# A change to a kernel

A Trainium2 kernel in Tile for eight cores. Each change is traced through the code before it is run; then its result is given, and at the end why.

## The inputs

From the reference program:

~~~python
kernel_name = 'mk_decoder_postln_d1_seqx_r4_0be323'
~~~

The reference program's inputs, by name, type and shape, before any split over the cores:

~~~text
x: bfloat16 [16, 256, 256]
ctx_1024: bfloat16 [16, 256, 256]
L0_attn_A: bfloat16 [256]
L0_attn_B: bfloat16 [256, 256]
L0_attn_W: bfloat16 [256, 256]
L0_attn_b: bfloat16 [256]
L0_xattn_Wq: bfloat16 [256, 256]
L0_xattn_bq: bfloat16 [256]
L0_xattn_Wk: bfloat16 [256, 256]
L0_xattn_bk: bfloat16 [256]
L0_xattn_Wv: bfloat16 [256, 256]
L0_xattn_bv: bfloat16 [256]
L0_xattn_Wo: bfloat16 [256, 256]
L0_xattn_bo: bfloat16 [256]
L0_ffn_router_w1: bfloat16 [256, 128]
L0_ffn_router_w2: bfloat16 [128, 16]
L0_ffn_w1: bfloat16 [16, 256, 512]
L0_ffn_w2: bfloat16 [16, 256, 512]
L0_ffn_w3: bfloat16 [16, 512, 256]
~~~

## The kernel

This version passes the check below.

~~~python
import numpy as np
import ml_dtypes
from contextlib import ExitStack
from types import SimpleNamespace
import concourse.bass as bass
from concourse import mybir
F32 = mybir.dt.float32
BF16 = mybir.dt.bfloat16
I32 = mybir.dt.int32
ACT = mybir.ActivationFunctionType
ALU = mybir.AluOpType
PSUM = bass.MemoryType.PSUM
WIN = 50
QW = 178
NPM = 5
def input_shard_spec():
    ax = ("core_a", "core_b", "hbm")
    return {"x": (ax, None, None), "ctx_1024": (ax, None, None)}
def _consts():
    pos = np.arange(256, dtype=np.float64)
    inv = 1.0 / 10000.0 ** (np.arange(0, 16, 2) / 16.0)
    fr = pos[None, :] * np.concatenate([inv, inv])[:, None]
    sgn = np.where(np.arange(16) < 8, -1.0, 1.0)[:, None]
    cos, sin = np.cos(fr), np.sin(fr) * sgn
    tabq = np.tile(np.concatenate([cos, sin], 0) / 4.0, (4, 1))
    tabkc = np.tile(cos, (8, 1))
    tabks = np.tile(sin, (8, 1))
    k = np.arange(128)[:, None]
    q = np.arange(256)[None, :]
    m0 = (np.abs(q - k) <= WIN).astype(np.float64)
    m1 = (np.abs(q - k - 128) <= WIN).astype(np.float64)
    ex = np.zeros((128, 2, 128))
    for hf in range(2):
        for j in range(4):
            for i in range(32):
                ex[(hf * 4 + j) * 16 + i % 16, hf, j * 32 + i] = 1
    iota = np.tile(np.arange(256)[None, :], (128, 1))
    parts = [np.eye(128), tabq, tabkc, tabks, m0, m1, ex.reshape(128, 256), iota]
    return np.concatenate(parts, 1).astype(ml_dtypes.bfloat16)
def _body(kx, safe):
    with ExitStack() as st:
        tc, nc, ins, out = kx.tc, kx.tc.nc, kx.ins, kx.out
        cb, cf, ti = kx.cb, kx.cf, kx.ti
        PE, DVE, SC, GP = nc.tensor, nc.vector, nc.scalar, nc.gpsimd
        cp = st.enter_context(tc.tile_pool(name="cp", bufs=1))
        wp = st.enter_context(tc.tile_pool(name="wp", bufs=1))
        rp = st.enter_context(tc.tile_pool(name="rp", bufs=2))
        psB = st.enter_context(tc.tile_pool(name="psB", bufs=2, space=PSUM))
        psC = st.enter_context(tc.tile_pool(name="psC", bufs=1, space=PSUM))
        est = ExitStack()
        ps = SimpleNamespace(E=est.enter_context(tc.tile_pool(name="psE", bufs=4, space=PSUM, reuse_waits="tile")))
        def pA2():
            return ps.A.tile([128, 1024], F32, tag="A", name="psA2")
        def pA(dt=F32):
            if ps.E is None:
                v = pA2()[:, 0:512]
            else:
                v = ps.E.tile([128, 512], F32, tag="E", name="psE1")[:]
            return v if dt == F32 else v.bitcast(BF16)
        def pB(dt=F32):
            t = psB.tile([128, 512], F32, tag="B", name="psB1")
            return t[:] if dt == F32 else t[:].bitcast(BF16)
        cd = psC.tile([128, 1024], F32, name="cd")
        def pD(dt=F32):
            v = cd[:, 512:1024]
            return v if dt == F32 else v.bitcast(BF16)
        cbt = cp.tile([128, 1920], BF16, name="cbt")
        def shared(tag, nm, kb=4):
            return cp.tile([128, kb * 512], BF16, tag=tag, name=nm)
        s5 = shared("S5", "xcn")
        xn = s5[:, 0:1024].rearrange("p (a b) -> p a b", a=4)
        cn = s5[:, 1024:2048].rearrange("p (a b) -> p a b", a=4)
        wn = {}
        s1 = shared("S1", "wn1")
        s3 = shared("S3", "wn2")
        s2 = shared("S2", "wtr")
        s4 = shared("S4", "xcT")
        s6 = shared("S6", "vaug")
        s7 = shared("S7", "kqcat", 9)
        def part(t, i, a=2):
            return t[:, i * 512:(i + 1) * 512].rearrange("p (a b) -> p a b", a=a)
        for i, n in enumerate(("L0_attn_B", "L0_attn_W", "L0_xattn_Wq", "L0_xattn_Wk")):
            wn[n] = part(s1, i)
        for i, n in enumerate(("L0_xattn_Wv", "L0_xattn_Wo")):
            wn[n] = part(s3, i)
        rows = cp.tile([1, 6, 256], BF16, name="rows")
        cft = cp.tile([128, 130], F32, name="cft")
        tit = cp.tile([64, 128], I32, name="tit")
        rw1 = cp.tile([128, 2, 128], BF16, name="rw1")
        rw2 = cp.tile([128, 16], BF16, name="rw2")
        def wload(eng, n):
            eng.dma_start(out=wn[n], in_=ins[n][:, :].rearrange("(j p) f -> p j f", p=128))
        def xload(b):
            nc.sync.dma_start(out=xn[:, 2 * b:2 * b + 2, :], in_=ins["x"][b].rearrange("(h p) d -> p h d", p=128))
        xload(0)
        nc.scalar.dma_start(out=cbt[:, 0:128], in_=cb[:, 0:128])
        wload(nc.sync, "L0_attn_B")
        nc.scalar.dma_start(out=cn, in_=ins["ctx_1024"][:, :, :].rearrange("b (h p) d -> p (b h) d", p=128))
        for i, n in enumerate(("L0_attn_A", "L0_xattn_bk", "L0_attn_b", "L0_xattn_bq", "L0_xattn_bv", "L0_xattn_bo")):
            nc.gpsimd.dma_start(out=rows[0:1, i, :], in_=ins[n][:].rearrange("(o d) -> o d", o=1))
        wload(nc.sync, "L0_attn_W")
        xload(1)
        wload(nc.scalar, "L0_xattn_Wk")
        wload(nc.sync, "L0_xattn_Wq")
        nc.scalar.dma_start(out=cbt[:, 128:], in_=cb[:, 128:])
        wload(nc.sync, "L0_xattn_Wv")
        nc.sync.dma_start(out=cft[:], in_=cf[:, :])
        wload(nc.sync, "L0_xattn_Wo")
        nc.sync.dma_start(out=rw1[:], in_=ins["L0_ffn_router_w1"][:, :].rearrange("(j p) f -> p j f", p=128))
        nc.sync.dma_start(out=rw2[:], in_=ins["L0_ffn_router_w2"][:, :])
        nc.sync.dma_start(out=tit[:], in_=ti[:, :])
        wg = []
        for g in range(4):
            wt = wp.tile([128, 12288], BF16, name=f"wt{g}")
            v = (wt[:, 0:4096].rearrange("p (e j f) -> p e j f", e=4, j=2),
                 wt[:, 4096:8192].rearrange("p (e j f) -> p e j f", e=4, j=2),
                 wt[:, 8192:12288].rearrange("p (e j f) -> p e j f", e=4, j=4))
            wg.append(v)
            for t, n in zip(v, ("L0_ffn_w1", "L0_ffn_w2", "L0_ffn_w3")):
                nc.sync.dma_start(out=t, in_=ins[n][g * 4:(g + 1) * 4].rearrange("e (j p) f -> p e j f", p=128))
        o = 128
        ident = cbt[:, 0:128]
        tabq = cbt[:, o:o + 256]; o += 256
        tabkc = cbt[:, o:o + 256]; o += 256
        tabks = cbt[:, o:o + 256]; o += 256
        mask = cbt[:, o:o + 512]; o += 512
        expand = cbt[:, o:o + 256]; o += 256
        iota = cbt[:, o:o + 256]
        identf = cft[:, 0:128]
        ones = cp.tile([1, 256], BF16, name="ones")
        DVE.memset(ones[:], 1.0)
        onec = cp.tile([128, 1], BF16, name="onec")
        DVE.memset(onec[:], 1.0)
        mhalf = cp.tile([128, 2], F32, name="mhalf")
        DVE.memset(mhalf[:], -0.5)
        vaug = s6[:].rearrange("p (a h i) -> p a h i", a=4, i=32)
        DVE.memset(vaug[:, :, :, 16:17], 1.0)
        rw2f = cp.tile([128, 32], F32, name="rw2f")
        DVE.memset(rw2f[:], 0.0)
        nb = cp.tile([64, 2], F32, name="nb")
        DVE.memset(nb[:], 0.0)
        pms = []
        def warm(n):
            wz = pms[0][:, 0:512]
            for _ in range(n):
                PE.matmul(cd[:, 0:512], wz[:, 0:128], wz, start=True, stop=True)
        for i in range(NPM):
            pm = cp.tile([128, 1336], BF16, name=f"pm{i}")
            pms.append(pm)
            if i == 0:
                DVE.memset(pm[:, 0:512], 0.0)
            DVE.memset(pm[:].rearrange("p (u x) -> p u x", u=2)[:, :, QW:334], 0.0)
        xT = s4[:, 0:1024].rearrange("p (a b) -> p a b", a=2)
        cT = s4[:, 1024:2048].rearrange("p (a b) -> p a b", a=2)
        def tr_act(src, dst, b, cpy, pool=None):
            p = (pool or pA)(BF16)
            for d in range(2):
                for t in range(2):
                    PE.transpose(p[:, d * 256 + t * 128:d * 256 + (t + 1) * 128], src[:, b * 2 + t, d * 128:(d + 1) * 128], ident)
            cpy(dst[:, :, b * 256:(b + 1) * 256], p[:, 0:512].rearrange("p (d t) -> p d t", d=2))
        def tr_w(n):
            p = pA(BF16)
            for k in range(2):
                for j in range(2):
                    PE.transpose(p[:, k * 256 + j * 128:k * 256 + (j + 1) * 128], wn[n][:, j, k * 128:(k + 1) * 128], ident)
            return p[:, 0:512]
        flat = lambda t: t.rearrange("p a b -> p (a b)")
        BT = part(s2, 0)
        WT = part(s2, 1)
        cols = cp.tile([128, 10], F32, name="cols")
        bperm = cp.tile([1, 16, 32], BF16, name="bperm")
        bks = cp.tile([1, 16, 16], BF16, name="bks")
        def acols():
            pcol = pD()
            PE.matmul(pcol[:, 0:1], rows[:, 0, 0:128], ones[0:1, 0:1], start=True, stop=True)
            PE.matmul(pcol[:, 1:2], rows[:, 0, 128:256], ones[0:1, 0:1], start=True, stop=True)
            DVE.tensor_copy(cols[:, 0:2], pcol[:, 0:2])
        hT = cp.tile([128, 2, 512], BF16, name="hT")
        def ssm_u(b):
            cs = slice(b * 256, (b + 1) * 256)
            pu = pB()
            for n in range(2):
                for k in range(2):
                    PE.matmul(pu[:, n * 256:(n + 1) * 256], BT[:, k, n * 128:(n + 1) * 128], xT[:, k, cs], start=(k == 0), stop=(k == 1))
            return pu
        def scan(b, pu, ns=(0, 1)):
            cs = slice(b * 256, (b + 1) * 256)
            for n in ns:
                DVE.tensor_tensor_scan(hT[:, n, cs], cols[:, n:n + 1].broadcast_to([128, 256]),
                                       pu[:, n * 256:(n + 1) * 256], 0.0, ALU.mult, ALU.add)
        def rstd_of(mv, nm):
            ve = rp.tile([128, 2], F32, name="ve" + nm, tag="ve")
            r = rp.tile([128, 2], F32, name="rstd" + nm, tag="rstd")
            GP.tensor_scalar(ve[:], mv[:, :, 1], 1e-5, None, ALU.add)
            GP.tensor_tensor(r[:], ve[:], mhalf[:], ALU.pow)
            return r
        x1t = cp.tile([128, 1024], F32, tag="S8", name="x1")
        x1 = x1t[:].rearrange("p (a b) -> p a b", a=4)
        x1T = cp.tile([128, 2, 512], BF16, name="x1T")
        def ln1_a(b):
            py = pB()
            for h in range(2):
                t = 2 * b + h
                pys = py[:, h * 256:(h + 1) * 256]
                PE.matmul(pys, ones[0:1, 0:128], rows[0:1, 2, :], start=(h == 0), stop=False, skip_group_check=True)
                PE.matmul(pys, ident, xn[:, t, :], start=False, stop=False, skip_group_check=True)
            return py
        def ln1_b(b, py):
            mv = rp.tile([128, 2, 2], F32, name="mv1", tag="mv")
            for n in range(2):
                for h in range(2):
                    t = 2 * b + h
                    PE.matmul(py[:, h * 256:(h + 1) * 256], hT[:, n, t * 128:(t + 1) * 128], WT[:, n, :], start=False, stop=(n == 1), skip_group_check=True)
            for h in range(2):
                bs = rp.tile([128, 6], F32, name="bs", tag="bs", bufs=4)
                DVE.bn_stats(bs[:], py[:, h * 256:(h + 1) * 256])
                DVE.bn_aggr(mv[:, h, :], bs[:])
            return py, mv, rstd_of(mv, "1")
        def ln1_x(b, py, mv, r):
            for h in range(2):
                DVE.tensor_scalar(x1[:, 2 * b + h, :], py[:, h * 256:(h + 1) * 256], mv[:, h, 0:1], r[:, h:h + 1], ALU.subtract, ALU.mult)
        def ln1_c(b):
            pt = pB()
            for h in range(2):
                for d in range(2):
                    PE.transpose(pt[:, d * 256 + h * 128:d * 256 + (h + 1) * 128], x1[:, 2 * b + h, d * 128:(d + 1) * 128], identf)
            SC.copy(x1T[:, :, b * 256:(b + 1) * 256], pt.rearrange("p (d t) -> p d t", d=2))
        wkA = s2[:, 1024:1536].rearrange("p (k h i) -> p k h i", k=2, i=16)
        wkB = s2[:, 1536:2048].rearrange("p (k h i) -> p k h i", k=2, i=16)
        wq = cp.tile([128, 2, 16, 32], BF16, name="wq")
        wvT = part(s3, 2)
        woT = part(s3, 3)
        kr = cp.tile([128, 2, 512], BF16, name="kr")
        kcat = s7[:, 0:2048].rearrange("p (a b) -> p a b", a=4)
        qcat = s7[:, 2048:4096].rearrange("p (a b) -> p a b", a=4)
        def prep_k():
            hv = lambda i: rows[:, i, :].rearrange("o (h i) -> o h i", i=16)
            GP.tensor_copy(bks[:, :, 0:8], hv(1)[:, :, 8:16])
            GP.tensor_copy(bks[:, :, 8:16], hv(1)[:, :, 0:8])
            GP.tensor_copy(bperm[:, :, 0:16], hv(3))
            GP.tensor_copy(bperm[:, :, 16:24], hv(3)[:, :, 8:16])
            GP.tensor_copy(bperm[:, :, 24:32], hv(3)[:, :, 0:8])
            srcs = [bperm[:].rearrange("o h i -> o (h i)")[:, g * 128:(g + 1) * 128] for g in range(4)]
            srcs += [rows[:, 1, 0:128], rows[:, 1, 128:256]]
            srcs += [bks[:].rearrange("o h i -> o (h i)")[:, g * 128:(g + 1) * 128] for g in range(2)]
            return srcs
        def kqcols(srcs):
            pc = pD()
            for i, s in enumerate(srcs):
                PE.matmul(pc[:, i:i + 1], s, ones[0:1, 0:1], start=True, stop=True)
            DVE.tensor_copy(cols[:, 2:10], pc[:, 0:8])
        def prep_wk():
            pv = tr_w("L0_xattn_Wk").rearrange("p (k h i) -> p k h i", k=2, i=16)
            SC.copy(wkA, pv)
            SC.copy(wkB[:, :, :, 0:8], pv[:, :, :, 8:16])
            SC.copy(wkB[:, :, :, 8:16], pv[:, :, :, 0:8])
        def prep_q():
            pv = tr_w("L0_xattn_Wq").rearrange("p (k h i) -> p k h i", k=2, i=16)
            SC.copy(wq[:, :, :, 0:16], pv)
            SC.copy(wq[:, :, :, 16:24], pv[:, :, :, 8:16])
            SC.copy(wq[:, :, :, 24:32], pv[:, :, :, 0:8])
        def kproj(b, m):
            cs = slice(b * 256, (b + 1) * 256)
            p = pB() if b else pA()
            for i, wk in enumerate((wkA, wkB)):
                for k in range(2):
                    PE.matmul(p[:, i * 256:(i + 1) * 256], wk[:, k].rearrange("p h i -> p (h i)")[:, m * 128:(m + 1) * 128], cT[:, k, cs], start=(k == 0), stop=(k == 1))
            return p
        def kstt(b, m, p):
            cs = slice(b * 256, (b + 1) * 256)
            t1 = rp.tile([128, 256], BF16, name="t1", tag="t1")
            t2 = rp.tile([128, 256], BF16, name="t2", tag="t2")
            DVE.scalar_tensor_tensor(t1[:], p[:, 0:256], cols[:, 6 + m:7 + m], tabkc, ALU.add, ALU.mult)
            DVE.scalar_tensor_tensor(t2[:], p[:, 256:512], cols[:, 8 + m:9 + m], tabks, ALU.add, ALU.mult)
            DVE.tensor_tensor(kr[:, m, cs], t1[:], t2[:], ALU.add)
        def kexp(b, gg):
            cs = slice(b * 256, (b + 1) * 256)
            p = pB() if b else pA()
            for i in range(2):
                PE.matmul(p[:, i * 256:(i + 1) * 256], expand[:, i * 128:(i + 1) * 128], kr[:, gg, cs], start=True, stop=True)
            SC.copy(kcat[:, gg * 2:gg * 2 + 2, cs], p.rearrange("p (g t) -> p g t", g=2))
        def vproj(b):
            p = pB() if b else pA()
            for h in range(2):
                t = 2 * b + h
                ps = p[:, h * 256:(h + 1) * 256]
                for k in range(2):
                    PE.matmul(ps, cT[:, k, t * 128:(t + 1) * 128], wvT[:, k, :], start=(k == 0), stop=False)
                PE.matmul(ps, ones[0:1, 0:128], rows[0:1, 4, :], start=False, stop=True)
            SC.copy(vaug[:, 2 * b:2 * b + 2, :, 0:16], p.rearrange("p (t h i) -> p t h i", t=2, i=16))
        def qproj(b, gg):
            cs = slice(b * 256, (b + 1) * 256)
            p = pB()
            for i in range(2):
                g = gg * 2 + i
                for k in range(2):
                    PE.matmul(p[:, i * 256:(i + 1) * 256], wq[:, k, g * 4:(g + 1) * 4, :].rearrange("p h i -> p (h i)"), x1T[:, k, cs], start=(k == 0), stop=(k == 1))
            return p
        def qstt(b, gg, p):
            cs = slice(b * 256, (b + 1) * 256)
            for i in range(2):
                g = gg * 2 + i
                DVE.scalar_tensor_tensor(qcat[:, g, cs], p[:, i * 256:(i + 1) * 256], cols[:, 2 + g:3 + g], tabq, ALU.add, ALU.mult)
        attnT = cp.tile([128, 2, 512], BF16, name="attnT")
        pmi = [0]
        mband = bass.AP(tensor=mask.tensor, offset=mask.offset, ap=[mask.ap[0], [0, 2], [334, 2], [1, QW]])
        recs = cp.tile([128, 4, 16], F32, name="recs")
        mneg = cp.tile([128, 512], BF16, name="mneg")
        GP.tensor_scalar(mneg[:], mask, -1.0, 1e9, ALU.add, ALU.mult)
        mnegb = bass.AP(tensor=mneg[:].tensor, offset=mneg[:].offset, ap=[mneg[:].ap[0], [334, 2], [1, QW]])
        if safe:
            mbias = cp.tile([128, 512], F32, name="mbias")
            DVE.tensor_scalar(mbias[:], mask, -1.0, 1e9, ALU.add, ALU.mult)
        def safe_pm(b, i):
            pm = pms[pmi[0] % NPM]
            pmi[0] += 1
            c = b * 256
            for u in range(2):
                j = (i % 2) * 2 + u
                r = slice(32 * j, 32 * j + 32)
                for qt in range(2):
                    S = pA()
                    PE.matmul(S[:, 0:256], qcat[r, i // 2, c + qt * 128:c + (qt + 1) * 128], kcat[r, i // 2, c:c + 256], start=True, stop=True)
                    sm = rp.tile([128, 256], F32, name="sm", tag="th", bufs=1)
                    mx = rp.tile([128, 1], F32, name="mx", tag="mx")
                    e = rp.tile([128, 256], BF16, name="e", tag="t1")
                    DVE.tensor_tensor(sm[:], S[:, 0:256], mbias[:, qt * 256:(qt + 1) * 256], ALU.add)
                    DVE.tensor_reduce(mx[:], sm[:], mybir.AxisListType.X, ALU.max)
                    DVE.tensor_scalar(mx[:], mx[:], -1.0, None, ALU.mult)
                    SC.activation(e[:], sm[:], ACT.Exp, bias=mx[:, 0:1])
                    pt = pA(BF16)
                    for kt in range(2):
                        PE.transpose(pt[:, kt * 128:(kt + 1) * 128], e[:, kt * 128:(kt + 1) * 128], ident)
                    DVE.tensor_copy(pm[:, u * 668:u * 668 + 512].rearrange("p (k x) -> p k x", k=2)[:, :, qt * 128:(qt + 1) * 128],
                                    pt[:, 0:256].rearrange("p (k x) -> p k x", k=2))
            return pm
        pvb = {}
        def attn(b):
            c = b * 256
            pvs = pvb[b] = [pB(), pB()] if b else [cd[:, 0:512], cd[:, 512:1024]]
            blk = lambda t, w: t.rearrange("p (k w) -> p k w", w=w)[:, :, 0:QW]
            def scores(i):
                sc = pA2()[:]
                if b:
                    for u in range(2):
                        PE.matmul(sc[:, u * 512:(u + 1) * 512].rearrange("p (k w) -> p k w", k=2)[:, :, 0:QW], ident, mnegb,
                                  start=True, stop=False, skip_group_check=True)
                for kt in range(2):
                    for u in range(2):
                        j = (i % 2) * 2 + u
                        r = slice(32 * j, 32 * j + 32)
                        PE.matmul(sc[:, u * 512 + kt * 256:u * 512 + kt * 256 + QW], kcat[r, i // 2, c + kt * 128:c + (kt + 1) * 128],
                                  qcat[r, i // 2, c + 78 * kt:c + 78 * kt + QW], start=(b == 0), stop=True, skip_group_check=True)
                return sc
            def softm(sc):
                pm = pms[pmi[0] % NPM]
                pmi[0] += 1
                v = blk(pm[:], 334)
                SC.activation(v, blk(sc, 256), ACT.Exp)
                if not b:
                    v4 = v.rearrange("p (u k) w -> p u k w", u=2)
                    DVE.tensor_tensor(v4, v4, mband, ALU.mult)
                return pm
            def pv(i, pm):
                for u in range(2):
                    h = i * 2 + u
                    for qt in range(2):
                        for kt in range(2):
                            o_ = u * 668 + kt * 256 + qt * 128
                            PE.matmul(pvs[qt][:, h * 32:h * 32 + 17], pm[:, o_:o_ + 128],
                                      vaug[:, b * 2 + kt, h, 0:17], start=(kt == 0), stop=(kt == 1))
            pl = []
            for i in range(8):
                pl.append(safe_pm(b, i) if safe else softm(scores(i)))
                if i >= 2:
                    pv(i - 2, pl[i - 2])
                if i < 7:
                    yield
            pv(6, pl[6])
            pv(7, pl[7])
            yield
        def norm(b):
            c = b * 256
            pvs = pvb[b]
            p = pD(BF16) if b else cd[:, 0:512].bitcast(BF16)
            for qt in range(2):
                rec = recs[:, b * 2 + qt, :]
                at = rp.tile([128, 256], BF16, name="at", tag="at")
                v = pvs[qt].rearrange("p (h w) -> p h w", w=32)
                DVE.reciprocal(rec, v[:, :, 16])
                DVE.tensor_tensor(at[:].rearrange("p (h w) -> p h w", w=16), v[:, :, 0:16],
                                  rec.rearrange("p (h o) -> p h o", o=1).broadcast_to([128, 16, 16]), ALU.mult)
                for d in range(2):
                    PE.transpose(p[:, d * 256 + qt * 128:d * 256 + (qt + 1) * 128], at[:, d * 128:(d + 1) * 128], ident)
            SC.copy(attnT[:, :, c:c + 256], p[:, 0:512].rearrange("p (d t) -> p d t", d=2))
        x2 = cp.tile([128, 4, 256], F32, name="x2")
        x2b = cp.tile([128, 4, 256], BF16, name="x2b")
        def post_a(b):
            x2p = rp.tile([128, 2, 256], F32, name="x2p", tag="x2p")
            mv = rp.tile([128, 2, 2], F32, name="mv2", tag="mv")
            p = pD()
            for h in range(2):
                PE.matmul(p[:, h * 256:(h + 1) * 256], ones[0:1, 0:128], rows[0:1, 5, :], start=(h == 0), stop=False, skip_group_check=True)
            for h in range(2):
                t = 2 * b + h
                for d in range(2):
                    PE.matmul(p[:, h * 256:(h + 1) * 256], attnT[:, d, t * 128:(t + 1) * 128], woT[:, d, :], start=False, stop=(d == 1), skip_group_check=True)
            bss = []
            for h in range(2):
                t = 2 * b + h
                DVE.tensor_tensor(x2p[:, h, :], p[:, h * 256:(h + 1) * 256], x1[:, t, :], ALU.add)
                bs = rp.tile([128, 6], F32, name="bs", tag="bs", bufs=4)
                bss.append(bs)
                if h:
                    DVE.bn_stats(bss[0][:], x2p[:, 0, :])
            DVE.bn_stats(bss[1][:], x2p[:, 1, :])
            for h in range(2):
                DVE.bn_aggr(mv[:, h, :], bss[h][:])
            return x2p, mv, rstd_of(mv, "2")
        def post_b(b, x2p, mv, r):
            for h in range(2):
                t = 2 * b + h
                DVE.tensor_scalar(x2[:, t, :], x2p[:, h, :], mv[:, h, 0:1], r[:, h:h + 1], ALU.subtract, ALU.mult)
                GP.tensor_copy(x2b[:, t, :], x2[:, t, :])
            pt = pD()
            for h in range(2):
                for d in range(2):
                    PE.transpose(pt[:, d * 256 + h * 128:d * 256 + (h + 1) * 128], x2[:, 2 * b + h, d * 128:(d + 1) * 128], identf)
            hi = rp.tile([128, 512], BF16, name="hi", tag="hi")
            SC.copy(hi[:], pt)
            return pt, hi
        def post_c(b, pt, hi):
            lo = rp.tile([128, 512], BF16, name="lo", tag="lo")
            DVE.tensor_tensor(lo[:], pt, hi[:], ALU.subtract)
            return hi, lo
        def router_a(b, hi, lo):
            ph = pD()
            for i, t in enumerate((hi, lo)):
                for k in range(2):
                    PE.matmul(ph[:, 0:256], rw1[:, k, :], t[:, k * 256:(k + 1) * 256], start=(i == 0 and k == 0), stop=(i == 1 and k == 1))
            th = rp.tile([128, 256], F32, name="th", tag="th", bufs=1)
            SC.activation(th[:], ph[:, 0:256], ACT.Tanh, scale=0.5)
            return ph, th
        def router_b(b, ph, th):
            sh = rp.tile([128, 256], F32, name="sh", tag="sh", bufs=1)
            DVE.scalar_tensor_tensor(sh[:], th[:], 1.0, ph[:, 0:256], ALU.add, ALU.mult)
            pl = pD()
            for hf in range(2):
                PE.matmul(pl[hf * 32:hf * 32 + 32, 0:128], rw2f[:], sh[:, hf * 128:(hf + 1) * 128], start=True, stop=True)
            return pl
        def topk(b, pl):
            lv = rp.tile([64, 192], F32, name="lv", tag="lv")
            lw = rp.tile([64, 128], F32, name="lw", tag="lw")
            tk[b] = lv
            DVE.scalar_tensor_tensor(lv[:, 0:128].bitcast(I32), pl[0:64, 0:128].bitcast(I32), -256, tit[:], ALU.bitwise_and, ALU.bitwise_or)
            cur = lv[:, 0:128]
            for r in range(8):
                v = lv[:, 128 + 8 * r:136 + 8 * r]
                DVE.max(v, cur)
                if r < 7:
                    DVE.match_replace(lw[:], v, cur, -3.0e38)
                    cur = lw[:]
                yield
        tk = {}
        def merge(b):
            lv = tk[b]
            M = rp.tile([16, 64], F32, name="M", tag="M")
            h1 = lv[32:48, 128:192]
            rev = bass.AP(tensor=h1.tensor, offset=h1.offset + 63, ap=[h1.ap[0], [-1, 64]])
            DVE.tensor_tensor(M[:], lv[0:16, 128:192], rev, ALU.max)
            ii = rp.tile([16, 64], I32, name="ii", tag="ii")
            idx = rp.tile([16, 64], BF16, name="idx", tag="idx")
            DVE.tensor_scalar(ii[:], M[:].bitcast(I32), 255, None, ALU.bitwise_and)
            DVE.tensor_copy(idx[:], ii[:])
            return M, idx
        def weights(b, M):
            lv = tk[b]
            sc = -0.5 if b else -1.0
            mx = rp.tile([16, 1], F32, name="mx", tag="mx1")
            DVE.tensor_tensor(mx[:], lv[0:16, 128:129], lv[32:48, 128:129], ALU.max)
            DVE.tensor_scalar(nb[0:16, b:b + 1], mx[:], sc, None, ALU.mult)
            DVE.tensor_scalar(nb[32:48, b:b + 1], mx[:], sc, None, ALU.mult)
            eL = rp.tile([64, 128], F32, name="eL", tag="eL", bufs=1)
            eM = rp.tile([16, 64], F32, name="eM", tag="eM", bufs=1)
            fn = ACT.Tanh if b else ACT.Exp
            SC.activation(eM[:], M[:], fn, bias=nb[0:16, b:b + 1], scale=-sc)
            SC.activation(eL[:], lv[:, 0:128], fn, bias=nb[:, b:b + 1], scale=-sc)
            if b:
                dL = rp.tile([64, 128], F32, name="dL", tag="dL", bufs=1)
                for t, n in ((eM, 16), (eL, 64)):
                    d = dL[0:n, 0:t[:].shape[1]]
                    DVE.tensor_scalar(d, t[:], -1.0, 1.0, ALU.mult, ALU.add)
                    DVE.reciprocal(d, d)
                    DVE.scalar_tensor_tensor(t[:], t[:], 1.0, d, ALU.add, ALU.mult)
            Z = rp.tile([64, 1], F32, name="Z", tag="Z")
            S = rp.tile([16, 2], F32, name="S", tag="S")
            DVE.tensor_reduce(S[:, 0:1], eM[:], mybir.AxisListType.X, ALU.add)
            DVE.tensor_reduce(Z[:], eL[:], mybir.AxisListType.X, ALU.add)
            DVE.tensor_tensor(S[:, 1:2], Z[0:16, :], Z[32:48, :], ALU.add)
            DVE.scalar_tensor_tensor(S[:, 0:1], S[:, 1:2], 1e-9, S[:, 0:1], ALU.mult, ALU.add)
            DVE.reciprocal(S[:, 0:1], S[:, 0:1])
            wv = rp.tile([16, 64], BF16, name="wv", tag="wv")
            DVE.tensor_scalar(wv[:], eM[:], S[:, 0:1], None, ALU.mult)
            return wv
        XTs, PTs = [], []
        Zl = []
        Ps = {}
        def gather_a(b, idx, eg):
            if eg == 0:
                XTs.append(shared("S1" if b == 0 else "S3", f"XT{b}")[:].rearrange("p (d e c) -> p d e c", d=2, e=16))
                Ps[b] = shared("S5", f"P{b}")[:].rearrange("p (d e c) -> p d e c", d=2, e=16)
            P = Ps[b]
            pi = pD()
            for e in range(8):
                ee = eg * 8 + e
                PE.matmul(pi[:, e * 64:(e + 1) * 64], ident[0:16, ee:ee + 1].broadcast_to([16, 128]), idx[:], start=True, stop=True)
            ib = rp.tile([128, 512], BF16, name="ib", tag="ib", bufs=2)
            SC.copy(ib[:], pi)
            for hf in range(2):
                DVE.tensor_scalar(P[:, hf, eg * 8:(eg + 1) * 8, :].rearrange("p e c -> p (e c)"), ib[:], cft[:, 128 + hf:129 + hf], None, ALU.is_equal)
        def gather_b(b, eg, cps):
            P, XT = Ps[b], XTs[b]
            if b == 0:
                pa = pA2()
            for dt in range(2):
                pg = pB() if b else pa[:, dt * 512:(dt + 1) * 512]
                for hf in range(2):
                    PE.matmul(pg, x2b[:, b * 2 + hf, dt * 128:(dt + 1) * 128],
                              P[:, hf, eg * 8:(eg + 1) * 8, :].rearrange("p e c -> p (e c)"), start=(hf == 0), stop=(hf == 1))
                cps[dt](XT[:, dt, eg * 8:(eg + 1) * 8, :].rearrange("p e c -> p (e c)"), pg)
        def pt_cols(b, idx, wv):
            pc = pD()
            for i, t in enumerate((idx, wv)):
                for par in range(2):
                    PE.matmul(pc[par * 64:(par + 1) * 64, i * 8:(i + 1) * 8], t[:], ident[0:16, par:16:2], start=True, stop=True)
            wc = rp.tile([128, 16], F32, name="wc", tag="wc")
            DVE.tensor_copy(wc[:], pc[:, 0:16])
            PTt = cp.tile([128, 1024], F32, tag="S8", name="PT1")[:].bitcast(BF16) if b else shared("S4", "PT0")[:]
            PTs.append(PTt.rearrange("p (e c) -> p e c", e=8))
            return wc
        def pt_build(b, wc, p_, eng):
            eng.tensor_scalar(PTs[b][:, p_, :], iota, wc[:, p_:p_ + 1], wc[:, 8 + p_:9 + p_], ALU.is_equal, ALU.mult)
        def ffn(b, hooks):
            XT = XTs[b]
            acc = cd[:, 0:512]
            Zt = shared("S6", f"Z{b}")[:].rearrange("p (e c) -> p e c", e=8)
            hhs = {}
            def combine(p_):
                for hf in range(2):
                    PE.matmul(acc[:, hf * 256:(hf + 1) * 256], PTs[b][:, p_, hf * 128:(hf + 1) * 128], Zt[:, p_],
                              start=(p_ == 0 and hf == 0), stop=(p_ == 7), skip_group_check=True)
            def gv(p_):
                w1, w2, w3 = wg[p_ // 2]
                pa = pA2()
                pg, pv = pa[:, 0:512], pa[:, 512:1024]
                for w, pp in ((w1, pg), (w2, pv)):
                    for i in range(2):
                        e = 2 * p_ + i
                        for ft in range(4):
                            for dt in range(2):
                                PE.matmul(pp[:, i * 256 + ft * 64:i * 256 + (ft + 1) * 64], w[:, e % 4, dt, ft * 128:(ft + 1) * 128], XT[:, dt, e, :],
                                          start=(dt == 0), stop=(dt == 1))
                sg = rp.tile([128, 512], BF16, name="sg", tag="sg", bufs=3)
                SC.activation(sg[:], pg, ACT.Silu)
                hh = hhs[p_] = rp.tile([128, 8, 64], BF16, name="hh", tag="hh", bufs=3)
                DVE.tensor_tensor(hh[:].rearrange("p a b -> p (a b)"), pv, sg[:], ALU.mult)
            def yz(p_):
                w3, hh = wg[p_ // 2][2], hhs[p_]
                py = pB()
                for ft in range(4):
                    for i in range(2):
                        e = 2 * p_ + i
                        PE.matmul(py[i * 64:(i + 1) * 64, 0:256], hh[:, i * 4 + ft, :], w3[:, e % 4, ft, :], start=(ft == 0), stop=(ft == 3))
                SC.copy(Zt[:, p_], py[:, 0:256])
            for p_ in range(8):
                gv(p_)
                if p_ >= 1:
                    yz(p_ - 1)
                if p_ >= 2:
                    combine(p_ - 2)
                for h in hooks.get(p_, ()):
                    h()
            yz(7)
            combine(6)
            combine(7)
            return acc
        def tail(b, acc):
            chk = b == 0 and not safe
            W = 514 if chk else 512
            fin = cp.tile([128, W], BF16, name=f"fin{b}")
            if chk:
                ok = rp.tile([128, 64], F32, name="ok", tag="ok")
                okc = rp.tile([128, 1], F32, name="okc", tag="okc")
                sf = recs[:].rearrange("p a b -> p (a b)")
                DVE.tensor_scalar(ok[:], sf, 1e25, None, ALU.is_lt)
                DVE.scalar_tensor_tensor(ok[:], sf, 1e-30, ok[:], ALU.is_gt, ALU.mult)
                DVE.tensor_reduce(okc[:], ok[:], mybir.AxisListType.X, ALU.min)
                DVE.tensor_copy(fin[:, 512:514], okc[:, 0:1].broadcast_to([128, 2]))
            x3p = rp.tile([128, 2, 256], F32, name="x3p", tag="x2p")
            mv = rp.tile([128, 2, 2], F32, name="mv3", tag="mv")
            for h in range(2):
                DVE.tensor_tensor(x3p[:, h, :], acc[:, h * 256:(h + 1) * 256], x2[:, 2 * b + h, :], ALU.add)
                bs = rp.tile([128, 6], F32, name="bs", tag="bs", bufs=4)
                DVE.bn_stats(bs[:], x3p[:, h, :])
                DVE.bn_aggr(mv[:, h, :], bs[:])
            r = rstd_of(mv, "3")
            for h in range(2):
                DVE.tensor_scalar(fin[:, h * 256:(h + 1) * 256], x3p[:, h, :], mv[:, h, 0:1], r[:, h:h + 1], ALU.subtract, ALU.mult)
            evt = shared("S7", "every0", 9) if b == 0 else wp.tile([128, 12288], BF16, tag="wt0", name="every1")
            ev = evt[:, 0:8 * W].rearrange("p (r f) -> p r f", r=8)
            with tc.collective(replica_groups=[list(range(8))], shared_outs=[ev], sems=1) as cc:
                (recv,) = cc.sems
                cc.remote_dma_broadcast_einops(ev, fin[:], remote_sem=recv, repeat="R p f -> S p R f")
                cc.wait_inc(recv, 16, acquire=[ev])
            for h, eng in ((0, nc.sync), (1, nc.scalar if b else nc.sync)):
                eng.dma_start(out=out[:, :, :].rearrange("(r b) (h p) d -> b h p r d", r=8, p=128)[b, h],
                              in_=ev[:, :, h * 256:(h + 1) * 256])
            return ev
        def check(ev):
            okr = rp.tile([128, 1], BF16, name="okr", tag="okr")
            DVE.tensor_reduce(okr[:], ev[:, :, 512], mybir.AxisListType.X, ALU.min)
            po = pD()
            PE.matmul(po[0:1, 0:1], okr[:], onec[:], start=True, stop=True)
            DVE.tensor_copy(kx.okn[:], po[0:1, 0:1])
        E = mybir.EngineType
        st.enter_context(tc.manual_schedule(engines={E.PE, E.Activation, E.DVE}))
        step = lambda g: next(g, None)
        warm(5)
        tr_act(xn, xT, 0, DVE.tensor_copy)
        warm(2)
        DVE.tensor_copy(flat(BT), tr_w("L0_attn_B"))
        acols()
        pu = ssm_u(0)
        SC.copy(flat(WT), tr_w("L0_attn_W"))
        tr_act(cn, cT, 0, SC.copy)
        scan(0, pu)
        py = ln1_a(0)
        srcs = prep_k()
        prep_wk()
        l0 = ln1_b(0, py)
        kqcols(srcs)
        kp0 = kproj(0, 0)
        prep_q()
        kp1 = kproj(0, 1)
        kstt(0, 0, kp0)
        ln1_x(0, *l0)
        SC.copy(flat(wvT), tr_w("L0_xattn_Wv"))
        kexp(0, 0)
        ln1_c(0)
        kstt(0, 1, kp1)
        vproj(0)
        tr_act(xn, xT, 1, DVE.tensor_copy)
        q0 = qproj(0, 0)
        q1 = qproj(0, 1)
        kexp(0, 1)
        qstt(0, 0, q0)
        tr_act(cn, cT, 1, DVE.tensor_copy)
        qstt(0, 1, q1)
        pu = ssm_u(1)
        pw = tr_w("L0_xattn_Wo")
        DVE.tensor_copy(flat(woT), pw)
        est.close()
        ps.E = None
        ps.A = st.enter_context(tc.tile_pool(name="psA", bufs=2, space=PSUM, reuse_waits="tile"))
        DVE.tensor_scalar(rw2f[:, 0:16], rw2[:], 0.5, None, ALU.mult)
        g = attn(0)
        step(g)
        step(g)
        scan(1, pu, (0,))
        step(g)
        scan(1, pu, (1,))
        step(g)
        py = ln1_a(1)
        step(g)
        l1 = ln1_b(1, py)
        step(g)
        step(g)
        step(g)
        kp0 = kproj(1, 0)
        norm(0)
        ln1_x(1, *l1)
        ln1_c(1)
        pa0 = post_a(0)
        kstt(1, 0, kp0)
        kp1 = kproj(1, 1)
        pb0 = post_b(0, *pa0)
        kexp(1, 0)
        kstt(1, 1, kp1)
        pc0 = post_c(0, *pb0)
        ra0 = router_a(0, *pc0)
        q0 = qproj(1, 0)
        kexp(1, 1)
        rb0 = router_b(0, *ra0)
        qstt(1, 0, q0)
        q1 = qproj(1, 1)
        tkg = topk(0, rb0)
        step(tkg)
        qstt(1, 1, q1)
        vproj(1)
        g = attn(1)
        for i in range(6):
            step(g)
            step(tkg)
        step(tkg)
        step(tkg)
        M, idx = merge(0)
        gather_a(0, idx, 0)
        step(g)
        gather_a(0, idx, 1)
        step(g)
        gather_b(0, 0, (SC.copy, DVE.tensor_copy))
        norm(1)
        gather_b(0, 1, (SC.copy, DVE.tensor_copy))
        wv = weights(0, M)
        wc0 = pt_cols(0, idx, wv)
        pt_build(0, wc0, 0, DVE)
        pt_build(0, wc0, 1, DVE)
        V = SimpleNamespace()
        def h0():
            V.pa = post_a(1)
            for p_ in range(2, 5):
                pt_build(0, wc0, p_, DVE)
        def h1():
            V.pb = post_b(1, *V.pa)
            for p_ in range(5, 8):
                pt_build(0, wc0, p_, DVE)
        def h2():
            V.ra = router_a(1, *post_c(1, *V.pb))
        def h3():
            V.tk = topk(1, router_b(1, *V.ra))
            step(V.tk)
        def rounds(n):
            def f():
                for _ in range(n):
                    step(V.tk)
            return f
        def h5():
            V.M, V.idx = merge(1)
            gather_a(1, V.idx, 0)
        def h6():
            gather_b(1, 0, (SC.copy, SC.copy))
            gather_a(1, V.idx, 1)
        def h7():
            gather_b(1, 1, (SC.copy, SC.copy))
        acc = ffn(0, {0: [h0], 1: [h1], 2: [h2], 3: [h3, rounds(2)], 4: [rounds(4)], 5: [rounds(1), h5], 6: [h6], 7: [h7]})
        ev0 = tail(0, acc)
        wv = weights(1, V.M)
        wc1 = pt_cols(1, V.idx, wv)
        for p_ in range(8):
            pt_build(1, wc1, p_, GP)
        acc = ffn(1, {})
        tail(1, acc)
        if not safe:
            check(ev0)
def kernel(tc, ins, outs):
    nc = tc.nc
    cb_np = _consts()
    cb = nc.inline_tensor(cb_np, name="cb")
    cf_np = np.zeros((128, 130), np.float32)
    cf_np[:, :128] = np.eye(128)
    cf_np[:, 128] = np.arange(128)
    cf_np[:, 129] = np.arange(128) + 128
    cf = nc.inline_tensor(cf_np, name="cf")
    ti = nc.inline_tensor((np.arange(128, dtype=np.int32)[None, :] + 128 * (np.arange(64, dtype=np.int32)[:, None] >= 32)).astype(np.int32), name="ti")
    kx = SimpleNamespace(tc=tc, ins=ins, out=outs[0], cb=cb, cf=cf, ti=ti)
    with tc.tile_pool(name="gp", bufs=1) as gp:
        kx.okn = gp.tile([1, 1], I32, name="okn")
        _body(kx, False)
        n = nc.values_load(kx.okn[:], min_val=0, max_val=128)
        with tc.If(n < 128, preferred_fallthrough_block=False):
            _body(kx, True)
~~~

## The check

Each version is built for the chip and then run in the instruction-level simulator with its race detector on. The run must end, and the outputs must be finite and agree with the reference within bounds. A version can fail by a data race, a semaphore race, a deadlock, NaN or inf, wrong values, a read of memory that it has not written, or a refusal by the build. The simulator fills memory that was never written with NaN and refuses most reads of bytes that still belong to an earlier tile. Tile gives a tile its slot at its first write; tiles of one tag take their slots in the order in which the code first writes them, while other ready work may be reordered; a deadlock over slots is found when the kernel is built.

## Change 1, to the kernel above

~~~diff
--- before.py
+++ after.py
@@ -140,10 +140,10 @@
         nb = cp.tile([64, 2], F32, name="nb")
         DVE.memset(nb[:], 0.0)
         pms = []
-        def warm(n):
-            wz = pms[0][:, 0:512]
+        def warm(n, dst=None, src=None):
+            wz = cbt[:, 128:640] if src is None else src
             for _ in range(n):
-                PE.matmul(cd[:, 0:512], wz[:, 0:128], wz, start=True, stop=True)
+                PE.matmul(cd[:, 0:512] if dst is None else dst, wz[:, 0:128], wz, start=True, stop=True, skip_group_check=True)
         for i in range(NPM):
             pm = cp.tile([128, 1336], BF16, name=f"pm{i}")
             pms.append(pm)
@@ -341,6 +341,7 @@
             blk = lambda t, w: t.rearrange("p (k w) -> p k w", w=w)[:, :, 0:QW]
             def scores(i):
                 sc = pA2()[:]
+                warm(1, sc[:, 0:512])
                 if b:
                     for u in range(2):
                         PE.matmul(sc[:, u * 512:(u + 1) * 512].rearrange("p (k w) -> p k w", k=2)[:, :, 0:QW], ident, mnegb,
@@ -625,15 +626,17 @@
         E = mybir.EngineType
         st.enter_context(tc.manual_schedule(engines={E.PE, E.Activation, E.DVE}))
         step = lambda g: next(g, None)
-        warm(5)
+        wz0 = pms[0][:, 0:512]
+        warm(5, None, wz0)
         tr_act(xn, xT, 0, DVE.tensor_copy)
-        warm(2)
+        warm(2, None, wz0)
         DVE.tensor_copy(flat(BT), tr_w("L0_attn_B"))
         acols()
         pu = ssm_u(0)
         SC.copy(flat(WT), tr_w("L0_attn_W"))
         tr_act(cn, cT, 0, SC.copy)
         scan(0, pu)
+        tr_act(xn, xT, 1, DVE.tensor_copy)
         py = ln1_a(0)
         srcs = prep_k()
         prep_wk()
@@ -641,63 +644,66 @@
         kqcols(srcs)
         kp0 = kproj(0, 0)
         prep_q()
+        pu = ssm_u(1)
         kp1 = kproj(0, 1)
         kstt(0, 0, kp0)
         ln1_x(0, *l0)
-        SC.copy(flat(wvT), tr_w("L0_xattn_Wv"))
         kexp(0, 0)
+        pw = tr_w("L0_xattn_Wv")
         ln1_c(0)
+        SC.copy(flat(wvT), pw)
         kstt(0, 1, kp1)
-        vproj(0)
-        tr_act(xn, xT, 1, DVE.tensor_copy)
         q0 = qproj(0, 0)
         q1 = qproj(0, 1)
+        qstt(0, 0, q0)
         kexp(0, 1)
-        qstt(0, 0, q0)
-        tr_act(cn, cT, 1, DVE.tensor_copy)
+        vproj(0)
+        tr_act(cn, cT, 1, SC.copy)
         qstt(0, 1, q1)
-        pu = ssm_u(1)
         pw = tr_w("L0_xattn_Wo")
-        DVE.tensor_copy(flat(woT), pw)
         est.close()
         ps.E = None
         ps.A = st.enter_context(tc.tile_pool(name="psA", bufs=2, space=PSUM, reuse_waits="tile"))
+        g = attn(0)
+        step(g)
+        step(g)
+        scan(1, pu, (0,))
+        step(g)
+        DVE.tensor_copy(flat(woT), pw)
+        scan(1, pu, (1,))
+        step(g)
         DVE.tensor_scalar(rw2f[:, 0:16], rw2[:], 0.5, None, ALU.mult)
-        g = attn(0)
-        step(g)
-        step(g)
-        scan(1, pu, (0,))
-        step(g)
-        scan(1, pu, (1,))
         step(g)
         py = ln1_a(1)
+        kp0 = kproj(1, 0)
+        kstt(1, 0, kp0)
+        step(g)
+        step(g)
         step(g)
         l1 = ln1_b(1, py)
-        step(g)
-        step(g)
-        step(g)
-        kp0 = kproj(1, 0)
         norm(0)
+        kp1 = kproj(1, 1)
         ln1_x(1, *l1)
+        pa0 = post_a(0)
         ln1_c(1)
-        pa0 = post_a(0)
-        kstt(1, 0, kp0)
-        kp1 = kproj(1, 1)
+        kstt(1, 1, kp1)
+        kexp(1, 0)
+        q0 = qproj(1, 0)
+        warm(4)
+        qstt(1, 0, q0)
         pb0 = post_b(0, *pa0)
-        kexp(1, 0)
-        kstt(1, 1, kp1)
+        q1 = qproj(1, 1)
+        kexp(1, 1)
+        vproj(1)
+        warm(3)
         pc0 = post_c(0, *pb0)
+        qstt(1, 1, q1)
+        g = attn(1)
+        step(g)
         ra0 = router_a(0, *pc0)
-        q0 = qproj(1, 0)
-        kexp(1, 1)
+        step(g)
         rb0 = router_b(0, *ra0)
-        qstt(1, 0, q0)
-        q1 = qproj(1, 1)
         tkg = topk(0, rb0)
-        step(tkg)
-        qstt(1, 1, q1)
-        vproj(1)
-        g = attn(1)
         for i in range(6):
             step(g)
             step(tkg)
@@ -705,12 +711,11 @@
         step(tkg)
         M, idx = merge(0)
         gather_a(0, idx, 0)
-        step(g)
+        warm(2)
         gather_a(0, idx, 1)
-        step(g)
         gather_b(0, 0, (SC.copy, DVE.tensor_copy))
+        gather_b(0, 1, (SC.copy, DVE.tensor_copy))
         norm(1)
-        gather_b(0, 1, (SC.copy, DVE.tensor_copy))
         wv = weights(0, M)
         wc0 = pt_cols(0, idx, wv)
         pt_build(0, wc0, 0, DVE)
~~~

### Trace

1. Hunks, in order.
 - `warm` gains `dst`, `src` and `skip_group_check=True`. Its default operand becomes `cbt[:, 128:640]`, its default output stays `cd[:, 0:512]`.
 - `scores` issues `warm(1, sc[:, 0:512])` into the first bank of each psA tile.
 - The two opening warms take `wz0 = pms[0][:, 0:512]`.
 - `tr_act(xn, xT, 1, ...)` (tag E) and `ssm_u(1)` (tag B) move early.
 - The Wv transpose is split from its copy; `vproj(0)` and `tr_act(cn, cT, 1, ...)` (now SC) move.
 - `DVE.tensor_copy(flat(woT), pw)` moves from before `est.close()` to after the third `step(g)` of `attn(0)`.
 - `kproj(1, ·)`, `post_a`, `kexp`, `qproj`, `vproj(1)`, `router_a` and `router_b` move; `warm(4)`, `warm(3)` and `warm(2)` are added on `cd[:, 0:512]`.
 - Steps of `attn(1)` and `topk` are redistributed; `norm(1)` follows both `gather_b(0, ·)`.

2. Warm operands. The opening warms read `pms[0][:, 0:512]`, written by `DVE.memset(pm[:, 0:512], 0.0)`. The default now reads cbt columns 128 to 639, filled by `nc.scalar.dma_start(out=cbt[:, 128:], ...)`: tabq and half of the next tables, finite bf16. All operands are in SBUF, and the output is 512 fp32 columns, one bank. These bytes have a writer.

3. Does the warm inside `scores` spoil the sums? For b=0 the first real matmul into sc has `start=(b == 0)`, hence True, for each of kt=0 and kt=1, so columns 0:178 and 256:434 are overwritten. For b=1 the ident/mnegb matmul with `start=True` clears the bank's bits and writes the same two column blocks; the scores then add to those. The Trainium skill's PSUM page says that `first_mm` clears bits over the whole 2 KiB bank for the quadrants written, so warm's data cannot be accumulated onto. `blk(sc, 256)` reads only the 178-column blocks. The values survive.

4. Generator counts. attn yields seven times in the loop and once at the end, so it needs 8 steps. `attn(0)`: two, one after scan n=0, one after scan n=1, one after rw2f, then three: 8. `attn(1)`: one before router_a, one after it, six in the loop: 8. topk yields at the end of each r; six steps plus two give 8, and the eighth runs `DVE.max` for r=7. The former ninth step ran nothing. These agree.

5. Tag B, two slots.
 - `ssm_u(1)` takes a slot after scan(0) and keeps it until `scan(1, pu, (1,))`, inside attn(0).
 - ln1_c(0) takes py's slot after `ln1_x(0)`. q0 takes that slot after ln1_c's SC.copy.
 - q1 needs q0's slot; `qstt(0, 0, q0)` follows q1 in the text, but on DVE it needs only q0, cols and tabq, so PE waits and proceeds.
 
 Allocation comes from a free pool, so q0 need not take pu's slot. Next, `ln1_a(1)` takes q1's old slot and `kproj(1, 0)` takes pu's, both scans being earlier on DVE. kp1 follows kstt(1,0); ln1_c(1) follows ln1_x(1); kexp, q0, q1, kexp and vproj each wait on an SC copy, on kstt(1,1) or on a qstt that depends on nothing later. pvs of `attn(1)` are first written in pv(0), after vproj(1). No cycle here.

6. Tag E, four slots, first 14 tiles: x0, B, W, c0, x1, Wk, kp0, Wq, kp1, kexp, Wv, kexp, vproj, c1. kp0 is held until `kstt(0, 0, kp0)`, kp1 until `kstt(0, 1, kp1)`; at kp1's first write only kp0 needs later DVE work, and that needs no later PE work. The Wv tile is released by `SC.copy(flat(wvT), pw)` after ln1_c's copy, whose PE input does not need that release. These move freely.

7. The fifteenth E tile is Wo: `pw = tr_w("L0_xattn_Wo")`. PE writes it, and its only reader is `DVE.tensor_copy(flat(woT), pw)`. The change puts that reader after `est.close()` and after `psA` is opened. Which banks does psA get? psB holds 2, cd holds 2, psE held 4: all 8 of the banks that the skill gives PSUM. psA has `bufs=2` tiles of `[128, 1024]` F32, 4096 bytes per partition, two banks each: 4 banks. They must be exactly psE's four. Thus the Wo tile lies under one of the two psA slots, whichever way they are laid out.

8. First trips of attn(0), by engine in the written order; `tc.manual_schedule(engines={E.PE, E.Activation, E.DVE})` keeps it for these engines.
 - Step 1: PE warm and scores(0) into A1; SC Exp of A1; DVE `tensor_tensor(v4, v4, mband, ALU.mult)`.
 - Step 2: the same for A2.
 - DVE scan n=0.
 - Step 3: scores(2) in A1's or A2's slot, Exp, DVE mult.
 - Only then the DVE copy of pw.

 Could the copy run before the psA tile that covers it is first written? A1 and A2 together cover all four banks and both are written before step 3. Suppose Wo lies under A2. PE's first write of A2 must wait for the Wo tile's release, which depends on all its accessors, including the copy. On DVE the copy stands behind the mult of step 2, which needs Exp of A2, which needs the scores in A2. The cycle is PE A2 → DVE copy → DVE mult(1) → SC Exp → PE A2. Under A1 it is the same cycle one trip earlier, through mult(0). `reuse_waits="tile"` narrows the wait to the one tile but cannot spare the tile that still has a reader.

9. Could anything break this cycle? The copy is on DVE, a listed engine, so it is not hoisted. In the version before, the copy precedes `est.close()` and all attn(0) work on DVE, so A1 and A2 waited only on finished reads. If the close did not record the later reader, the bank would be overwritten and the copy would read another tile's bytes; how a closed pool treats a later reader is not in the printed lines.

10. Remaining places, briefly. `warm(4)`, `warm(3)` and `warm(2)` write `cd[:, 0:512]`; the last reader there is norm(0)'s `SC.copy(attnT...)`, earlier on SC, and ffn's acc starts with `start=True`. `post_a(0)` uses cd's second half after norm(0) has read pvs[1]. `gather_b(0, 1, ...)` before `norm(1)` uses psA tiles while pvs(1) stays in tag B. P0 in S5 follows the last xn read. All of these close.

11. Weighing. The delayed woT copy is met first, and its cycle holds for either bank placement. A stale read or a refusal over the closed pool is the lesser alternative. The forecast is a deadlock over the slot, probably found when the kernel is built.

Verdict before the run: it deadlocks (chance of passing: 6 in 100).

### Result

The version deadlocked.

~~~text
concourse.bass_interp.DeadlockException: Deadlock detected!
Tile every0_1427 (needed by I-1429, InstRemoteDMABroadcastHostgenTriggerAnt from kernel.py::612) is waiting for a slot of tag 'S7' of pool 'cp' (bufs=1); all of that tag's slots are held by kqcat_124.
If the tiles on a line above must be live at the same time, raise bufs= for their tag or give some of them another tag.
Core 0, ins I-382, BassTilePoolBoundary (release boundary of pool psE) from kernel.py::664 deadlocked waiting for instruction I-419, InstTensorCopy from kernel.py::672 to complete in instruction I-382
Core 0, ins I-382, BassTilePoolBoundary (release boundary of pool psE) from kernel.py::664 deadlocked waiting for instruction I-4480, BassTileRelease from test.py::544 to start in instruction I-382
Core 0, ins I-383, BassTilePoolBoundary (alloc boundary of pool psA) from kernel.py::666 deadlocked waiting for instruction I-382, BassTilePoolBoundary (release boundary of pool psE) from kernel.py::664 to start in instruction I-383
Core 0, ins I-387, InstMatmult from kernel.py::146 deadlocked waiting for instruction I-383, BassTilePoolBoundary (alloc boundary of pool psA) from kernel.py::666 to complete in instruction I-387
Core 0, ins I-388, InstMatmult from kernel.py::353 deadlocked waiting for instruction I-383, BassTilePoolBoundary (alloc boundary of pool psA) from kernel.py::666 to complete in instruction I-388
Core 0, ins I-388, InstMatmult from kernel.py::353 deadlocked waiting for instruction I-387, InstMatmult from kernel.py::146 to start in instruction I-388
Core 0, ins I-389, InstMatmult from kernel.py::353 deadlocked waiting for instruction I-383, BassTilePoolBoundary (alloc boundary of pool psA) from kernel.py::666 to complete in instruction I-389
Core 0, ins I-389, InstMatmult from kernel.py::353 deadlocked waiting for instruction I-387, InstMatmult from kernel.py::146 to start in instruction I-389
[cut]
~~~

## Trying a fix

Step 8 found it: psE's release boundary I-382 (line 664) waits for the woT copy I-419 (line 672), and psA's boundary I-383 and warm I-387 wait behind. The message is cut. The copy must precede `est.close()`. In the safe arm, `sm` before `router_b` similarly waits for `th`'s slot.

~~~diff
--- before.py
+++ after.py
@@ -322,5 +322,5 @@
                     S = pA()
                     PE.matmul(S[:, 0:256], qcat[r, i // 2, c + qt * 128:c + (qt + 1) * 128], kcat[r, i // 2, c:c + 256], start=True, stop=True)
-                    sm = rp.tile([128, 256], F32, name="sm", tag="th", bufs=1)
+                    sm = rp.tile([128, 256], F32, name="sm", tag="sh", bufs=1)
                     mx = rp.tile([128, 1], F32, name="mx", tag="mx")
                     e = rp.tile([128, 256], BF16, name="e", tag="t1")
@@ -662,4 +662,5 @@
         qstt(0, 1, q1)
         pw = tr_w("L0_xattn_Wo")
+        DVE.tensor_copy(flat(woT), pw)
         est.close()
         ps.E = None
@@ -670,5 +671,4 @@
         scan(1, pu, (0,))
         step(g)
-        DVE.tensor_copy(flat(woT), pw)
         scan(1, pu, (1,))
         step(g)
~~~

The copy then waits only for PE transposes, so psE closes before psA's first write. In the safe arm `th` stays live over one step of attn(1); `sm` under tag `sh`, of equal shape and one buffer, no longer waits for it, and `sh` is read by matmuls issued before the next `sm`. No space is added. The B slots and generator counts recount cleanly; a further hidden fault among the moved lines remains the risk. Chance of passing: 85 in 100.

The patched version passed the check.

The pass confirms the two edits together. The tag hunk was never run alone, so the second deadlock stays likely, and the patched version was not run on a chip. The patch cures the fault and gives up only the placing of the woT copy inside `attn(0)`. Moving the `step(g)` after `router_b` would also mend `sm`. "The copy then waits only for PE transposes" is too strong: DVE also keeps it behind `qstt(0, 1, q1)`. "The copy must precede `est.close()`" is too strict: by the rule below it need only stand ahead of the first DVE work that needs a psA tile.

## Why change 1 failed

A pool opened in a closed pool's space waits at its alloc boundary for the closed pool's release boundary, and that one waits for every reader of the old tiles. The message shows this for the woT copy and for psA's first matmuls. The way back is not in the printed lines and is read from the code: DVE keeps the copy behind the work of `attn(0)`, which needs scores in psA. In the original kernel the copy stood before `est.close()`, ahead of all `attn(0)` work on DVE.

The second rule, read from the code: with `bufs=1`, the next tile of a tag is not written before the last reader of the tile before it. If that reader is queued, on an engine kept in written order, behind this write or behind work that needs it, the two wait for each other. Before the change no `step(g)` stood between `router_a` and `router_b`.

On a chip. The build stops while the instructions are being ordered, so no program exists and nothing reaches a chip.

The trace in hindsight. The forecast of a deadlock was right; steps 7 and 8 decided it. Step 8's "`reuse_waits="tile"` narrows the wait to the one tile" does not hold while the instructions are being ordered: there the first `warm` into psA waits for the whole pool's boundary, so the bank under Wo is irrelevant to this deadlock. That was a guess about the builder. The result settles step 9's doubt: the release boundary did record the later reader.

Step 10 says "All of these close", but it passed over the likely second deadlock in the safe body, where `sm` and `th` shared a tag with one buffer. The patched version gives `sm` the tag "sh".

To carry over. When a tile's last reader is moved past the closing of its pool, check whether that reader is queued, on an engine kept in written order, behind work that needs the pool opened in the freed space. When a generator step is moved, check in each arm which tags are live across it.
